# A change to a kernel

A Trainium2 kernel in raw Bass. Each change is traced through the code before it is run; then its result is given, and at the end why.

## The inputs

From the reference program:

~~~python
kernel_name = 'mk_seq_postln_d1_jaxref_r8_2d0934'
~~~

The reference program's inputs, by name, type and shape:

~~~text
L0_attn_x: float32 [8, 512, 128]
L0_attn_qkv_w: float32 [384, 128]
L0_attn_qkv_b: float32 [384]
L0_attn_proj_w: float32 [128, 128]
L0_attn_proj_b: float32 [128]
L0_ffn_gate_w: float32 [128, 16]
L0_ffn_gate_b: float32 [16]
L0_ffn_shared_wg: float32 [128, 64]
L0_ffn_shared_wu: float32 [128, 64]
L0_ffn_shared_wd: float32 [64, 128]
L0_ffn_experts_wg: float32 [16, 128, 64]
L0_ffn_experts_wu: float32 [16, 128, 64]
L0_ffn_experts_wd: float32 [16, 64, 128]
~~~

## The kernel

This version passes the check below. Parts that the changes do not touch are left out, as marked.

~~~python
from contextlib import ExitStack
import numpy as np
import concourse.bass as bass
from concourse import mybir
F32 = mybir.dt.float32
F32R = mybir.dt.float32r
BF16 = mybir.dt.bfloat16
U32 = mybir.dt.uint32
ALU = mybir.AluOpType
ACT = mybir.ActivationFunctionType
AX = mybir.AxisListType
B, N, C = 8, 512, 128
H, HD = 16, 8
W = 32
G, HG = 4, 4
SB = N // W
T, SBT = N // 128, 128 // W
E, FF = 16, 64
NC_ = E // 2 + 1
EPS = 1e-5
SCALE = HD ** -0.5
# ... lines 22 to 39 stand in the diff
    with ctx:
        def sb(name, shape, dt=F32):
            return ctx.enter_context(nc.sbuf_tensor(name, shape, dt))
        def pb(name, shape):
            return ctx.enter_context(nc.psum_tensor(name, shape, F32))
# ... lines 45 to 51 stand in the diff
        q_bias = sb("q_bias", [128, 1])
        ramp = sb("ramp", [128, E])
        masked = sb("masked", [128, G, W])
        wqkv = sb("wqkv", [128, 3 * C])
# ... lines 56 to 62 stand in the diff
        gw = sb("gw", [128, E])
        gw_hi, gw_lo = sb("gw_hi", [128, E], F32R), sb("gw_lo", [128, E], F32R)
        wd = sb("wd", [128, E // 2, C])
        wd_sh = sb("wd_sh", [FF, C])
        xin = sb("xin", [128, T, C])
        xtin = sb("xtin", [128, N])
        xt4 = sb("xt4", [128, SB, HG, W])
        xb = sb("xb", [128, T, C])
        qk = sb("qk", [128, 2, N])
        rest = sb("rest", [128, 2, N])
        parts = sb("parts", [128, PARTS, 2, N], BF16)
        q_stack = sb("q_stack", [ROWS, H, N], BF16)
        k_stack = sb("k_stack", [ROWS, H, N], BF16)
        vbd = sb("vbd", [128, SB, G, HG, HD + 1])
        sf = sb("sf", [128, 2, G, SBT, W])
        mx = sb("mx", [128, 2, G * SBT])
        px = sb("px", [128, 2, G * SBT * W])
        pt = sb("pt", [128, 2, G, SBT, W])
        p_own = sb("p_own", [128, 2, G, SBT, W])
        p_prev = sb("p_prev", [128, 2, G, SBT, W])
        rden = sb("rden", [128, H])
        on = sb("on", [128, T, H, HD])
        ot = sb("ot", [128, N])
        y1 = sb("y1", [128, T, C])
# ... lines 87 to 114 stand in the diff
        const_act = sem("const_act")
        xt_in = sem("xt_in")
        x_in = sem("x_in")
        xb_done = sem("xb_done")
        q_mm, q_out = sem("q_mm"), sem("q_out")
        rest_done = sem("rest_done")
        part0_done, part1_done, part2_done = sem("part0_done"), sem("part1_done"), sem("part2_done")
        parts_out = sem("parts_out")
        stack_in = sem("stack_in")
        k_mm, k_out = sem("k_mm"), sem("k_out")
        v_mm, v_out = sem("v_mm"), sem("v_out")
# ... lines 126 to 129 left out
        sub_done = sem("sub_done")
        exp_done = sem("exp_done")
        pt_done = sem("pt_done")
        own_done = sem("own_done")
        prev_done = sem("prev_done")
        pv_mm = sem("pv_mm")
        rden_done = sem("rden_done")
        on_done = sem("on_done")
# ... lines 138 to 154 stand in the diff
        gated = sem("gated")
# ... lines 156 to 171 stand in the diff
            work(B - 2, B - 1, None)
            work(B - 1, None, None)
# ... lines 174 to 180 stand in the diff
                if not is_first(b):
                    sp.wait_ge(k_mm, b)
                    apart(sp)
                sp.dma_start(xtin[:, :], batch_of(xt, b)).then_inc(xt_in, 16)
            def load_x(b):
                if not is_first(b):
                    sp.wait_ge(v_mm, 4 * b)
                    apart(sp)
                    sp.wait_ge(xb_done, b)
                    apart(sp)
                for h in range(HG):
                    sp.dma_start(xt4[:, :, h, :], batch_of(xt, b).rearrange("p (s w) -> p s w", w=W)).then_inc(x_in, 16)
# ... lines 193 to 226 stand in the diff
                if not is_first(b):
                    sp.wait_ge(stack_in, STACK * b)
                    apart(sp)
                sp.wait_ge(part2_done, b + 1)
                apart(sp)
                for a in range(2):
                    sp.dma_start(qk_dram[a].rearrange("n p t -> p n t"), parts[:, :, a, :]).then_inc(parts_out, 16)
            def stack(b):
                sp.wait_ge(parts_out, 32 * b + 32)
                apart(sp)
                if not is_first(b):
                    sp.wait_ge(sc_mm, 4 * b)
                    apart(sp)
                rows = qk_dram.rearrange("a n (d h) t -> a (n d) (h t)", h=H)
                for n in range(PARTS):
                    each = slice(n * PARTS * HD, (n + 1) * PARTS * HD)
                    sp.dma_start(k_stack[each, :, :].rearrange("p h t -> p (h t)"), rows[1]).then_inc(stack_in, 16)
                    for m in range(PARTS):
                        sp.dma_start(q_stack[each, :, :][m * HD:(m + 1) * HD].rearrange("p h t -> p (h t)"),
                                     rows[0, n * HD:(n + 1) * HD, :]).then_inc(stack_in, 16)
# ... lines 247 to 261 left out
            spread_gates(B - 3)
            store_parts(B - 1)
            stack(B - 1)
            store(B - 3)
            for b in (B - 2, B - 1):
                spread_gates(b)
                store(b)
            sp.wait_ge(out_dma, 16 * B)
# ... lines 270 to 290 stand in the diff
                                           ALU.add).then_inc(xb_done, 1)
                    elif step[0] == "scores":
                        t = step[1]
                        pool.wait_ge(max_done, 4 * ba + t + 1)
                        flat = sf[:, t % 2].rearrange("p g s w -> p (g s) w")
                        pool.tensor_tensor(flat, flat, mx[:, t % 2, :].rearrange("p (a w) -> p a w", w=1)
                                           .broadcast_to([128, G * SBT, W]), ALU.subtract).then_inc(sub_done, 1)
                    elif step[0] == "exp":
                        t = step[1]
                        pool.wait_ge(pt_done, 4 * ba + t + 1)
                        if not (first and t < 2):
                            pool.wait_ge(pv_mm, 4 * ba + t - 1)
# ... lines 303 to 332 stand in the diff
                    kind = step[0]
# ... lines 334 to 347 stand in the diff
                            act.wait_ge(gates_out, 16 * bf)
                        act.activation(gt[:, :], m1[0:E, :], ACT.Copy).then_inc(gt_out, 1)
                    elif kind == "qk":
                        act.wait_ge(q_mm, bp + 1)
                        if not first_pre:
                            act.wait_ge(rest_done, bp)
                        act.activation(qk[:, 0, :], m0[:, :], ACT.Identity, bias=q_bias[:, 0:1],
                                       scale=SCALE).then_inc(q_out, 1)
                        act.wait_ge(k_mm, bp + 1)
                        act.activation(qk[:, 1, :], m1[:, :], ACT.Identity, bias=bqkv[:, 1:2]).then_inc(k_out, 1)
                        act.wait_ge(q_out, bp + 1)
                        act.wait_ge(k_out, bp + 1)
                        if not first_pre:
                            act.wait_ge(parts_out, 32 * bp)
                        act.activation(parts[:, 0], qk[:, :, :], ACT.Copy).then_inc(part0_done, 1)
                    elif kind == "split":
                        act.wait_ge(rest_done, bp + 1)
                        act.activation(parts[:, 1], rest[:, :, :], ACT.Copy).then_inc(part1_done, 1)
                    elif kind == "scores":
                        t = step[1]
                        act.wait_ge(sc_mm, 4 * ba + t + 1)
                        act.activation(sf[:, t % 2], sc[:, :, :, W:2 * W], ACT.Copy).then_inc(own_out, 1)
                    elif kind == "exp":
                        t = step[1]
                        act.wait_ge(sub_done, 4 * ba + t + 1)
                        act.activation(px[:, t % 2, :], sf[:, t % 2].rearrange("p g s w -> p (g s w)"),
                                       ACT.Exp).then_inc(exp_done, 1)
# ... lines 375 to 392 stand in the diff
                    done[0] += 1
                    ins.then_inc(s, 1)
                    dve.wait_ge(s, per * b + done[0])
# ... lines 396 to 415 stand in the diff
                link = chain(route, 16, b)
                e, v, eq, key, s1, v2, s2, sel, gates = (rt[:, n] for n in range(9))
                m1_, k1, m2, k2, den, rd = (rs[:, n] for n in range(6))
                ramps = ramp[:, :].rearrange("p (a e) -> p a e", a=1).broadcast_to([128, T, E])
                link(dve.tensor_scalar(e, e, 1.0, None, ALU.add))
                link(dve.reciprocal(v, e))
                def pick(val, top, kmax, chosen):
                    link(dve.tensor_reduce(top, val, AX.X, ALU.max))
                    link(dve.tensor_tensor(eq, val, per_token(top), ALU.is_equal))
                    link(dve.tensor_tensor(key, eq, ramps, ALU.mult))
# ... lines 426 to 430 left out
                dve.tensor_tensor(den, m1_, m2, ALU.add)
                link(dve.tensor_tensor(sel, s1, s2, ALU.add))
                dve.reciprocal(rd, den)
                link(dve.tensor_tensor(eq, sel, v, ALU.mult))
                link(dve.tensor_tensor(gates, eq, per_token(rd), ALU.mult))
            def work(bf, ba, bp):
                for step in steps(bf is not None, ba is not None, bp is not None):
                    first, first_pre = is_first(ba), is_first(bp)
                    kind = step[0]
                    if kind == "up":
# ... lines 441 to 467 stand in the diff
                        apart(dve)
                        picks = pick_prev[:, :].rearrange("p (a c w) -> p a c w", a=1, c=1)
                        s0 = 1 if t == 0 else 0
                        if t == 0:
                            dve.copy_predicated(sf[:, 0, :, 0, :],
                                                pick_prev[:, :].rearrange("p (a w) -> p a w", a=1).broadcast_to([128, G, W]),
                                                masked[:, :, :])
                        dve.copy_predicated(sf[:, t % 2, :, s0:SBT, :], picks.broadcast_to([128, G, SBT - s0, W]),
                                            sc[:, :, s0:SBT, 0:W]).then_inc(fold_done, 1)
# ... lines 477 to 479 left out
                    elif kind == "exp":
# ... lines 481 to 486 left out
                        if not (first and t < 2):
                            dve.wait_ge(pv_mm, 4 * ba + t - 1)
                        dve.tensor_tensor(p_own[:, t % 2], pt[:, t % 2],
                                          alibi_own[:, :, :].rearrange("p g (a w) -> p g a w", a=1)
                                          .broadcast_to([128, G, SBT, W]), ALU.mult).then_inc(own_done, 1)
                    elif kind == "pv":
                        t = step[1]
                        dve.wait_ge(pv_mm, 4 * ba + t + 1)
                        dve.reciprocal(rden[:, :], pv[:, :, HD]).then_inc(rden_done, 1)
                        dve.wait_ge(rden_done, 4 * ba + t + 1)
                        dve.tensor_tensor(on[:, t, :, :], pv[:, :, 0:HD],
                                          rden[:, :].rearrange("p (h a) -> p h a", a=1).broadcast_to([128, H, HD]),
                                          ALU.mult).then_inc(on_done, 1)
                    elif kind == "proj":
                        dve.wait_ge(y_mm, ba + 1)
                        dve.wait_ge(xb_done, ba + 1)
                        dve.tensor_tensor(y1[:, :, :], m1[:, :].rearrange("p (t d) -> p t d", t=T), xb[:, :, :],
                                          ALU.add).then_inc(y_out, 1)
# ... lines 505 to 535 stand in the diff
                return pe.matmul(dst, w_lo, xh[:, :], start=False, stop=True)
            def work(bf, ba, bp):
                for step in steps(bf is not None, ba is not None, bp is not None):
                    first, first_pre = is_first(ba), is_first(bp)
                    kind = step[0]
                    if kind == "up":
                        j = step[1]
# ... lines 543 to 551 stand in the diff
                        if j == 0:
                            pe.wait_ge(hid_done, NC_ * bf + 1)
                            if not (is_first(bf)):
                                pe.wait_ge(y2_done, bf)
                        else:
                            pe.wait_ge(gated, (NC_ - 1) * bf + j)
                        rows = FF if j == 0 else 128
                        for t in range(T):
                            last = pe.matmul(pd[:, t, :], hid[0:rows, j, 128 * t:128 * (t + 1)],
                                             wd_sh[:, :] if j == 0 else wd[:, j - 1, :],
                                             start=(j == 0 and t == 0), stop=(j == NC_ - 1), skip_group_check=True)
                        last.then_inc(down_mm, 1)
# ... lines 564 to 577 stand in the diff
                            pe.wait_ge(k_out, bp + 1)
                        for t in range(T):
                            last = pe.transpose(m1[0:E, 128 * t:128 * (t + 1)], rt[:, 8, t, :], ident[:, :])
# ... lines 581 to 590 stand in the diff
                        r = step[1]
                        if r == 0:
                            pe.wait_ge(x_in, X_IN * bp + X_IN)
                        if r == 0 and ba is not None:
                            pe.wait_ge(ot_out, ba + 1)
                        elif r == 0:
                            pe.wait_ge(q_out, bp + 1)
                        elif r == 1 and ba is not None:
                            pe.wait_ge(y_out, ba + 1)
                        elif r == 1:
                            pe.wait_ge(k_out, bp + 1)
                        else:
                            pe.wait_ge(v_out, 4 * bp + r - 1)
                        for s in range(SBT):
                            last = pe.matmul((m0, m1)[r % 2][:, 128 * s:128 * (s + 1)],
                                             xt4[:, SBT * r + s].rearrange("p h w -> p (h w)"),
                                             wqkv[:, 2 * C:3 * C], start=True, stop=True)
                        last.then_inc(v_mm, 1)
                    elif kind == "scores":
# ... lines 610 to 613 left out
                        for g in range(G):
                            for s in range(SBT):
                                n = SBT * t + s
                                k0 = W if n == 0 else 0
                                for h in range(HG):
                                    last = pe.matmul(sc[W * h:W * (h + 1), g, s, k0:2 * W],
                                                     q_stack[:, HG * g + h, W * n:W * (n + 1)],
                                                     k_stack[:, HG * g + h, W * (n - 1) + k0:W * (n + 1)],
                                                     start=True, stop=True, tile_position=(0, W * h))
                        last.then_inc(sc_mm, 1)
                    elif kind == "pv":
                        t = step[1]
                        pe.wait_ge(own_done, 4 * ba + t + 1)
                        pe.wait_ge(prev_done, 4 * ba + t + 1)
                        if t == 0:
# ... lines 629 to 634 stand in the diff
                                dst = pv[W * s:W * (s + 1), HG * g:HG * (g + 1), :].rearrange("p h d -> p (h d)")
                                last = pe.matmul(dst, p_own[:, t % 2, g, s, :],
                                                 vbd[:, b_, g].rearrange("p h d -> p (h d)"),
                                                 start=True, stop=(b_ == 0), tile_position=(0, W * s))
                                if b_ > 0:
                                    last = pe.matmul(dst, p_prev[:, t % 2, g, s, :],
                                                     vbd[:, b_ - 1, g].rearrange("p h d -> p (h d)"),
                                                     start=False, stop=True, tile_position=(0, W * s))
                        last.then_inc(pv_mm, 1)
                    elif kind == "heads_t":
                        pe.wait_ge(on_done, 4 * ba + 4)
                        if bp is not None:
                            pe.wait_ge(q_out, bp + 1)
                        for t in range(T):
                            last = pe.transpose(m0[:, 128 * t:128 * (t + 1)],
                                                on[:, t].rearrange("p h d -> p (h d)"), ident[:, :])
                        last.then_inc(ot_mm, 1)
                    elif kind == "proj":
# ... lines 653 to 655 left out
                        elif bp is not None:
                            pe.wait_ge(k_out, bp + 1)
                        for t in range(T):
                            last = pe.matmul(m1[:, 128 * t:128 * (t + 1)], ot[:, 128 * t:128 * (t + 1)], wp[:, :],
                                             start=True, stop=True)
                        last.then_inc(y_mm, 1)
                    elif kind == "x1_t":
                        pe.wait_ge(ln1, 4 * ba + 4)
                        if bp is not None:
                            pe.wait_ge(v_out, 4 * bp + 3)
# ... lines 666 to 677 stand in the diff
    key = (p % W)[:, None, None]
    q = np.arange(W)[None, None, :]
    own = np.where(key <= q, np.exp(slopes[head] * (key - q)), 0.0)
# ... lines 681 to 687 stand in the diff
    a = {k.replace("L0_", ""): np.asarray(v) for k, v in inputs.items()}
    c = np.ascontiguousarray
    def experts(routed, shared):
        return c(np.concatenate([routed.transpose(1, 0, 2).reshape(C, E * FF), shared], axis=1))
    def qkv_rows(w):
        q_k = w[:2 * C].reshape(2, H, HD, -1).transpose(0, 2, 1, 3).reshape((2 * C,) + w.shape[1:])
        return np.concatenate([q_k, w[2 * C:]])
    data = dict(
        x=c(a["attn_x"]), xt=c(a["attn_x"].transpose(0, 2, 1)), wqkv_t=c(qkv_rows(a["attn_qkv_w"]).T),
        qkv_b=c(qkv_rows(a["attn_qkv_b"]).reshape(3, C).T), wp_t=c(a["attn_proj_w"].T), proj_b=c(a["attn_proj_b"]),
        gate_w=c(a["ffn_gate_w"]), gate_b=c(a["ffn_gate_b"]),
        w_gate=experts(a["ffn_experts_wg"], a["ffn_shared_wg"]),
        w_up=experts(a["ffn_experts_wu"], a["ffn_shared_wu"]),
        w_down=c(a["ffn_experts_wd"].reshape(E // 2, 128, C).transpose(1, 0, 2).reshape(128, -1)),
# ... lines 702 to 710 left out
~~~

## The check

Each version is built for the chip and then run in the instruction-level simulator with its race detector on. The run must end, and the outputs must be finite and agree with the reference within bounds. A version can fail by a data race, a semaphore race, a deadlock, NaN or inf, wrong values, a read of memory that it has not written, or a refusal by the build. The simulator fills memory that was never written with NaN and refuses most reads of bytes that still belong to an earlier tile. The race detector takes semaphore waits and drains, with what follows from them, as order. Queue order serves between TensorE's matmuls and transposes, except in the row-tile case below; on another engine it does not order a compute instruction's write after an earlier compute instruction's read, whatever the distance. It also counts as data races, when nothing orders them, two engines on one PSUM bank and 32-partition quadrant, reads included; two matmuls from different row tiles of one tiling mode into one bank and quadrant; and two Pool instructions in which different Q7 cores both read or both write the same 16 partitions, the cores being counted from each operand's start partition. A wait on an engine's compute instruction covers its earlier compute instructions. Most reads of SBUF or PSUM bytes last written under another tensor's name are refused, padding included.

## Change 1, to the kernel above

~~~diff
--- before.py
+++ after.py
@@ -22,18 +22,18 @@
 MASKED = -1e30
 PARTS = 3
 ROWS = PARTS * PARTS * HD
-TURN = [("route_a",), ("up", 0), ("qk",), ("scores", 0), ("route_b",), ("up", 1), ("split",), ("up", 2), ("exp", 0),
-        ("scores", 1), ("down", 0), ("up", 3), ("gate", 1), ("pv", 0), ("exp", 1), ("up", 4), ("gate", 2), ("scores", 2), ("down", 1), ("up", 5),
-        ("pv", 1), ("exp", 2), ("gate", 3), ("down", 2), ("scores", 3), ("up", 6), ("gate", 4), ("pv", 2), ("down", 3),
-        ("exp", 3), ("up", 7), ("gate", 5), ("down", 4), ("up", 8), ("gate", 6), ("down", 5), ("pv", 3), ("gate", 7), ("down", 6),
-        ("heads_t",), ("gate", 8), ("v", 0), ("proj",), ("down", 7), ("v", 1), ("down", 8),
-        ("v", 2), ("v", 3), ("x1_t",), ("out",), ("xb",)]
+TURN = [("scores", 0), ("route_a",), ("up", 0), ("qk",), ("up", 1), ("scores", 1), ("route_b",), ("up", 2), ("exp", 0),
+        ("split",), ("down", 0), ("pv", 0), ("up", 3), ("scores", 2), ("exp", 1), ("up", 4), ("pv", 1),
+        ("scores", 3), ("up", 5), ("exp", 2), ("gate", 1), ("down", 1), ("pv", 2), ("gate", 2), ("up", 6), ("exp", 3), ("gate", 3),
+        ("down", 2), ("pv", 3), ("gate", 4), ("down", 3), ("up", 7), ("heads_t",), ("gate", 5), ("down", 4), ("proj",),
+        ("gate", 6), ("up", 8), ("down", 5), ("v", 0), ("v", 1), ("gate", 7), ("down", 6), ("v", 2), ("gate", 8), ("down", 7), ("v", 3),
+        ("x1_t",), ("down", 8), ("out",), ("xb",)]
 FFN_STEPS = ("up", "gate", "down", "route_a", "route_b", "out")
 PRE_STEPS = ("qk", "split", "v", "xb")
 def steps(ffn, att, pre):
     return [s for s in TURN if (ffn if s[0] in FFN_STEPS else pre if s[0] in PRE_STEPS else att)]
 def build(nc, x, xt, wqkv_t, qkv_b, wp_t, proj_b, gate_w, gate_b, w_gate, w_up, w_down, w_down_sh,
-          ident_in, head_mask_in, pick_in, own_in, prev_in, ramp_in, out):
+          ident_in, pick_in, own_in, prev_in, ramp_in, out):
     gates_dram = nc.dram_tensor("gates_scratch", [E, N], F32, kind="Internal").ap()
     qk_dram = nc.dram_tensor("qk_parts", [2, PARTS, HD * H, N], BF16, kind="Internal").ap()
     ctx = ExitStack()
@@ -45,7 +45,6 @@
         def sem(name):
             return ctx.enter_context(nc.semaphore(name))
         ident = sb("ident", [128, 128])
-        head_mask = sb("head_mask", [128, 128])
         pick_prev = sb("pick_prev", [128, W], U32)
         alibi_own = sb("alibi_own", [128, G, W])
         alibi_prev = sb("alibi_prev", [128, G, W])
@@ -56,7 +55,8 @@
         bqkv = sb("bqkv", [128, 3])
         wp = sb("wp", [128, C])
         pbias = sb("pbias", [128, C])
-        gbias = sb("gbias", [E, 1])
+        gbias = sb("gbias", [1, E])
+        ones = sb("ones", [1, 128])
         WW = E * FF + FF
         wg_hi, wg_lo = sb("wg_hi", [128, WW], F32R), sb("wg_lo", [128, WW], F32R)
         wu_hi, wu_lo = sb("wu_hi", [128, WW], F32R), sb("wu_lo", [128, WW], F32R)
@@ -87,28 +87,31 @@
         x1 = sb("x1", [128, T, C])
         x1r = sb("x1r", [128, T, C])
         xh, xl = sb("xh", [128, N], F32R), sb("xl", [128, N], F32R)
-        lt = sb("lt", [E, N])
         rt = sb("rt", [128, 12, T, E])
         rs = sb("rs", [128, 8, T])
         gt = sb("gt", [E, N])
         gate_rows = sb("gate_rows", [128, E // 2, N])
         th = sb("th", [128, 2, N])
-        ga = sb("ga", [128, N])
+        ga = sb("ga", [128, 2, N])
         hid = sb("hid", [128, NC_, N])
         wg, wu = (hid[:, :, :].rearrange("p c n -> p (c n)")[:, n * WW:(n + 1) * WW] for n in range(2))
         stats = sb("stats", [128, T, 6])
-        mv = sb("mv", [128, T, 2])
-        rstd = sb("rstd", [128, T])
+        mv1, mv2 = sb("mv1", [128, T, 2]), sb("mv2", [128, T, 2])
+        rstd1, rstd2 = sb("rstd1", [128, T]), sb("rstd2", [128, T])
+        shift2 = sb("shift2", [128, T])
         minus_half = sb("minus_half", [128, T])
         y2 = sb("y2", [128, T, C])
         ob = sb("ob", [128, T, C])
         sc = pb("sc", [128, G, SBT, 2 * W])
-        pv = pb("pv", [128, H, HD + 1])
+        bank = pb("bank", [128, N])
+        pv = bank[:, 0:H * (HD + 1)].rearrange("p (h d) -> p h d", d=HD + 1)
+        logits = bank[:, N - T * E:N].rearrange("p (t e) -> p t e", e=E)
         m0 = pb("m0", [128, N])
         m1 = pb("m1", [128, N])
         pg = pb("pg", [128, N])
         pu = pb("pu", [128, N])
         pd = pb("pd", [128, T, C])
+        qkv_in = sem("qkv_in")
         const_in = sem("const_in")
         const_dve = sem("const_dve")
         const_pool = sem("const_pool")
@@ -138,17 +141,16 @@
         ot_mm, ot_out = sem("ot_mm"), sem("ot_out")
         y_mm, y_out = sem("y_mm"), sem("y_out")
         ln1 = sem("ln1")
-        rstd1, rstd2 = sem("rstd1"), sem("rstd2")
+        rstd1_done, rstd2_done = sem("rstd1_done"), sem("rstd2_done")
         x1t_mm = sem("x1t_mm")
         xh_out, xl_out = sem("xh_out"), sem("xl_out")
         x1r_done = sem("x1r_done")
-        lg_mm, lg_out = sem("lg_mm"), sem("lg_out")
-        lt_mm, ez_out = sem("lt_mm"), sem("ez_out")
+        logit_mm, ez_out = sem("logit_mm"), sem("ez_out")
         route = sem("route")
         gt_mm, gt_out = sem("gt_mm"), sem("gt_out")
         gates_out = sem("gates_out")
-        gates_in = sem("gates_in")
-        up_mm = sem("up_mm")
+        gates_in = (sem("gates_in_first"), sem("gates_in_second"))
+        gate_mm, up_mm = sem("gate_mm"), sem("up_mm")
         tanh_out = sem("tanh_out")
         ga_done = sem("ga_done")
         hid_done = sem("hid_done")
@@ -156,16 +158,19 @@
         down_mm = sem("down_mm")
         y2_done = sem("y2_done")
         ln2 = sem("ln2")
+        ob_done = sem("ob_done")
         out_dma = sem("out_dma")
         X_IN = 16 * (HG + 1)
+        CONST_IN = 16 * 13
         STACK = 16 * 4 * PARTS
         block = ctx.enter_context(nc.Block())
         def apart(eng):
             eng.nop(nofuse=True)
         def is_first(b):
             return isinstance(b, int) and b == 0
-        def turns(eng, work):
+        def turns(eng, work, start_up):
             work(None, None, 0)
+            start_up()
             work(None, 0, 1)
             with eng.Fori(0, B - 2) as i:
                 work(i, i + 1, i + 2)
@@ -174,7 +179,7 @@
         @block.sync
         def _(sp):
             for dst, src in ((wqkv[:, :], wqkv_t), (bqkv[:, :], qkv_b)):
-                sp.dma_start(dst, src).then_inc(const_in, 16)
+                sp.dma_start(dst, src).then_inc(qkv_in, 16)
             def batch_of(dram, b):
                 return dram[b, :, :] if isinstance(b, int) else dram[bass.ds(b, 1), :, :].rearrange("b r c -> (b r) c")
             def load_xt(b):
@@ -193,34 +198,36 @@
                 sp.dma_start(xin[:, :, :], batch_of(x, b).rearrange("(t p) d -> p t d", p=128)).then_inc(x_in, 16)
             load_xt(0)
             load_x(0)
-            for dst, src in ((ident[:, :], ident_in), (head_mask[:, :], head_mask_in),
-                             (pick_prev[:, :], pick_in),
+            for dst, src in ((ident[:, :], ident_in), (pick_prev[:, :], pick_in),
                              (alibi_own[:, :, :], own_in.rearrange("p (g w) -> p g w", g=G)),
                              (alibi_prev[:, :, :], prev_in.rearrange("p (g w) -> p g w", g=G)),
                              (pbias[:, :], proj_b.rearrange("(a n) -> a n", a=1).broadcast_to([128, C])),
-                             (wp[:, :], wp_t), (gw[:, :], gate_w), (wg, w_gate), (wu, w_up),
-                             (gbias[:, :], gate_b.rearrange("(n a) -> n a", a=1)),
-                             (ramp[:, :], ramp_in),
-                             (wd[:, :, :], w_down.rearrange("p (c d) -> p c d", d=C)),
+                             (wp[:, :], wp_t), (gw[:, :], gate_w),
+                             (gbias[:, :], gate_b.rearrange("(a n) -> a n", a=1)), (ramp[:, :], ramp_in)):
+                sp.dma_start(dst, src).then_inc(const_in, 16)
+            for dst, src in ((wg, w_gate), (wu, w_up), (wd[:, :, :], w_down.rearrange("p (c d) -> p c d", d=C)),
                              (wd_sh[:, :], w_down_sh)):
                 sp.dma_start(dst, src).then_inc(const_in, 16)
             def spread_gates(b):
                 sp.wait_ge(gt_out, b + 1)
                 apart(sp)
                 if not (isinstance(b, int) and b == 0):
-                    sp.wait_ge(gates_in, 32 * b)
-                    apart(sp)
+                    for half in gates_in:
+                        sp.wait_ge(half, 32 * b)
+                        apart(sp)
                     sp.wait_ge(gated, (NC_ - 1) * b)
                     apart(sp)
                 sp.dma_start(gates_dram, gt[:, :]).then_inc(gates_out, 16)
                 sp.wait_ge(gates_out, 16 * b + 16)
                 apart(sp)
-                for e in range(2):
-                    sp.dma_start(gate_rows[FF * e:FF * (e + 1), :, :],
-                                 gates_dram.rearrange("(c e) n -> e c n", e=2)[e:e + 1, :, :]
-                                 .broadcast_to([FF, E // 2, N])).then_inc(gates_in, 16)
+                for half in range(2):
+                    c = half * E // 4
+                    for e in range(2):
+                        sp.dma_start(gate_rows[FF * e:FF * (e + 1), c:c + E // 4, :],
+                                     gates_dram.rearrange("(c e) n -> e c n", e=2)[e:e + 1, c:c + E // 4, :]
+                                     .broadcast_to([FF, E // 4, N])).then_inc(gates_in[half], 16)
             def store(b):
-                sp.wait_ge(ln2, 4 * b + 4)
+                sp.wait_ge(ob_done, b + 1)
                 apart(sp)
                 sp.dma_start(batch_of(out, b).rearrange("(t p) d -> p t d", p=128), ob[:, :, :]).then_inc(out_dma, 16)
             def store_parts(b):
@@ -270,21 +277,24 @@
             apart(sp)
         @block.gpsimd
         def _(pool):
+            pool.memset(vbd[:, :, :, :, :], 0.0).then_inc(const_pool, 1)
+            pool.memset(ones[:, :], 1.0).then_inc(const_pool, 1)
             pool.memset(masked[:, :, :], MASKED).then_inc(const_pool, 1)
-            pool.memset(vbd[:, :, :, :, HD:HD + 1], 1.0).then_inc(const_pool, 1)
             pool.memset(minus_half[:, :], -0.5).then_inc(const_pool, 1)
-            pool.wait_ge(const_pool, 3)
-            pool.wait_ge(const_in, 16 * 16)
+            pool.wait_ge(const_pool, 4)
             for h in range(HG):
-                pool.tensor_copy(vbd[:, :, :, h, HD:HD + 1].rearrange("p s g a -> p (s g) a"),
-                                 head_mask[:, h * HD:h * HD + 1].rearrange("p (s a) -> p s a", s=1)
-                                 .broadcast_to([128, SB * G, 1])).then_inc(const_pool, 1)
+                pool.memset(vbd[W * h:W * (h + 1), :, :, h, HD:HD + 1].rearrange("p s g a -> p (s g) a"), 1.0)\
+                    .then_inc(const_pool, 1)
+            def start_up():
+                pool.wait_ge(const_in, CONST_IN)
             def work(bf, ba, bp):
                 for step in steps(bf is not None, ba is not None, bp is not None):
                     first, first_pre = is_first(ba), is_first(bp)
                     if step[0] == "xb":
                         pool.wait_ge(x_in, X_IN * bp + X_IN)
-                        if not first_pre:
+                        if first_pre:
+                            pool.wait_ge(const_in, CONST_IN)
+                        else:
                             pool.wait_ge(y_out, bp)
                         pool.tensor_tensor(xb[:, :, :], xin[:, :, :],
                                            pbias[:, :].rearrange("p (a d) -> p a d", a=1).broadcast_to([128, T, C]),
@@ -303,30 +313,37 @@
                         pool.tensor_tensor(p_prev[:, t % 2], pt[:, t % 2],
                                            alibi_prev[:, :, :].rearrange("p g (a w) -> p g a w", a=1)
                                            .broadcast_to([128, G, SBT, W]), ALU.mult).then_inc(prev_done, 1)
-                    elif step[0] == "route_a":
-                        pool.wait_ge(ln1, 4 * bf + 4)
-                        if not (is_first(bf)):
-                            pool.wait_ge(y2_done, bf)
-                        apart(pool)
-                        pool.tensor_copy(x1r[:, :, :], x1[:, :, :]).then_inc(x1r_done, 1)
+                    elif step[0] == "qk":
+                        pool.wait_ge(part0_done, bp + 1)
+                        pool.tensor_tensor(rest[:, :, :], qk[:, :, :], parts[:, 0], ALU.subtract).then_inc(rest_done, 1)
+                    elif step[0] == "split":
+                        pool.wait_ge(part1_done, bp + 1)
+                        pool.tensor_tensor(parts[:, 2], rest[:, :, :], parts[:, 1], ALU.subtract).then_inc(part2_done, 1)
                     elif step[0] == "gate":
                         j = step[1]
-                        pool.wait_ge(gates_in, 32 * bf + 32)
+                        pool.wait_ge(gates_in[0 if j <= E // 4 else 1], 32 * bf + 32)
                         pool.wait_ge(hid_done, NC_ * bf + j + 1)
                         pool.tensor_tensor(hid[:, j, :], hid[:, j, :], gate_rows[:, j - 1, :],
                                            ALU.mult).then_inc(gated, 1)
-                    elif step[0] in ("proj", "out"):
-                        s, done, b = (ln1, rstd1, ba) if step[0] == "proj" else (ln2, rstd2, bf)
-                        pool.wait_ge(s, 4 * b + 3)
-                        pool.tensor_tensor(rstd[:, :], rstd[:, :], minus_half[:, :], ALU.pow).then_inc(done, 1)
-            turns(pool, work)
+                    elif step[0] == "proj":
+                        pool.wait_ge(ln1, 4 * ba + 3)
+                        pool.tensor_tensor(rstd1[:, :], rstd1[:, :], minus_half[:, :], ALU.pow).then_inc(rstd1_done, 1)
+                    elif step[0] == "out":
+                        pool.wait_ge(ln2, 4 * bf + 4)
+                        pool.tensor_tensor(rstd2[:, :], rstd2[:, :], minus_half[:, :], ALU.pow).then_inc(rstd2_done, 1)
+                        pool.wait_ge(rstd2_done, 2 * bf + 1)
+                        pool.tensor_tensor(shift2[:, :], shift2[:, :], rstd2[:, :], ALU.mult).then_inc(rstd2_done, 1)
+            turns(pool, work, start_up)
         @block.scalar
         def _(act):
-            act.wait_ge(const_in, 16 * 16)
-            act.activation(wg_hi[:, :], wg, ACT.Copy).then_inc(const_act, 1)
-            act.activation(wu_hi[:, :], wu, ACT.Copy).then_inc(const_act, 1)
-            act.activation(gw_hi[:, :], gw[:, :], ACT.Copy).then_inc(const_act, 1)
+            act.wait_ge(qkv_in, 32)
             act.wait_ge(const_dve, 1)
+            act.wait_ge(const_pool, 8)
+            def start_up():
+                act.wait_ge(const_in, CONST_IN)
+                act.activation(gw_hi[:, :], gw[:, :], ACT.Copy).then_inc(const_act, 1)
+                act.activation(wg_hi[:, :], wg, ACT.Copy).then_inc(const_act, 1)
+                act.activation(wu_hi[:, :], wu, ACT.Copy).then_inc(const_act, 1)
             def work(bf, ba, bp):
                 for step in steps(bf is not None, ba is not None, bp is not None):
                     first, first_pre = is_first(ba), is_first(bp)
@@ -334,14 +351,15 @@
                     if kind == "up":
                         j = step[1]
                         rows = FF if j == 0 else 128
-                        act.wait_ge(up_mm, NC_ * bf + j + 1)
+                        act.wait_ge(gate_mm, NC_ * bf + j + 1)
                         act.activation(th[0:rows, j % 2, :], pg[0:rows, :], ACT.Tanh, scale=0.5).then_inc(tanh_out, 1)
                     elif kind == "route_a":
-                        act.wait_ge(lg_mm, bf + 1)
-                        act.activation(lt[:, :], m1[0:E, :], ACT.Identity, bias=gbias[:, 0:1]).then_inc(lg_out, 1)
-                        act.wait_ge(lt_mm, bf + 1)
-                        act.activation(rt[:, 0, :, :].rearrange("p t e -> p (t e)"), m0[:, 0:T * E], ACT.Exp,
-                                       scale=-1.0).then_inc(ez_out, 1)
+                        act.wait_ge(logit_mm, bf + 1)
+                        act.activation(rt[:, 0, :, :], logits, ACT.Exp, scale=-1.0).then_inc(ez_out, 1)
+                        act.wait_ge(ln1, 4 * bf + 4)
+                        if not is_first(bf):
+                            act.wait_ge(y2_done, bf)
+                        act.activation(x1r[:, :, :], x1[:, :, :], ACT.Copy, scale=2.0).then_inc(x1r_done, 1)
                     elif kind == "route_b":
                         act.wait_ge(gt_mm, bf + 1)
                         if not (is_first(bf)):
@@ -375,18 +393,39 @@
                     elif kind == "heads_t":
                         act.wait_ge(ot_mm, ba + 1)
                         act.activation(ot[:, :], m0[:, :], ACT.Identity, bias=bqkv[:, 2:3]).then_inc(ot_out, 1)
+                    elif kind == "v":
+                        r = step[1]
+                        act.wait_ge(v_mm, 4 * bp + r + 1)
+                        if ba is not None and r == 0:
+                            act.wait_ge(pv_mm, 4 * bp)
+                        for h in range(HG):
+                            mine = slice(W * h, W * (h + 1))
+                            last = act.activation(
+                                vbd[mine, SBT * r:SBT * (r + 1), :, h, 0:HD].rearrange("p s g d -> p (s g) d"),
+                                (m0, m1)[r % 2][mine, :].rearrange("p (a h d) -> p a h d", h=HG, d=HD)[:, :, h, :], ACT.Copy)
+                        last.then_inc(v_out, 1)
+                    elif kind == "out":
+                        act.wait_ge(rstd2_done, 2 * bf + 2)
+                        if not is_first(bf):
+                            act.wait_ge(out_dma, 16 * bf)
+                        for t in range(T):
+                            last = act.activation(ob[:, t, :], y2[:, t, :], ACT.Identity, scale=rstd2[:, t:t + 1],
+                                                  bias=shift2[:, t:t + 1])
+                        last.then_inc(ob_done, 1)
                     elif kind == "x1_t":
                         act.wait_ge(x1t_mm, ba + 1)
                         act.activation(xh[:, :], m0[:, :], ACT.Copy).then_inc(xh_out, 1)
-            turns(act, work)
+            turns(act, work, start_up)
         @block.vector
         def _(dve):
-            dve.wait_ge(const_in, 16 * 16)
+            dve.wait_ge(qkv_in, 32)
             dve.tensor_scalar(q_bias[:, :], bqkv[:, 0:1], SCALE, None, ALU.mult).then_inc(const_dve, 1)
-            dve.wait_ge(const_act, 3)
-            for lo, w, hi in ((wg_lo, wg, wg_hi), (wu_lo, wu, wu_hi), (gw_lo, gw[:, :], gw_hi)):
-                dve.tensor_tensor(lo[:, :], w, hi[:, :].bitcast(F32), ALU.subtract).then_inc(const_dve, 1)
-            dve.wait_ge(const_pool, 1)
+            def start_up():
+                dve.wait_ge(const_in, CONST_IN)
+                dve.wait_ge(const_pool, 8)
+                for n, (lo, w, hi) in enumerate(((gw_lo, gw[:, :], gw_hi), (wg_lo, wg, wg_hi), (wu_lo, wu, wu_hi))):
+                    dve.wait_ge(const_act, n + 1)
+                    dve.tensor_tensor(lo[:, :], w, hi[:, :].bitcast(F32), ALU.subtract).then_inc(const_dve, 1)
             def chain(s, per, b):
                 done = [0]
                 def link(ins, alone=False):
@@ -396,20 +435,14 @@
                     if alone:
                         apart(dve)
                 return link
-            def layer_norm(s, rs_done, src, dst, b):
-                link = chain(s, 4, b)
+            def mean_and_variance(link, src, mv, var):
                 for t in range(T):
                     last = dve.bn_stats(stats[:, t, :], src[:, t, :])
                 link(last, alone=True)
                 for t in range(T):
                     last = dve.bn_aggr(mv[:, t, :], stats[:, t, :])
                 link(last)
-                link(dve.tensor_scalar(rstd[:, :], mv[:, :, 1], EPS, None, ALU.add))
-                dve.wait_ge(rs_done, b + 1)
-                for t in range(T):
-                    last = dve.tensor_scalar(dst[:, t, :], src[:, t, :], mv[:, t, 0:1], rstd[:, t:t + 1],
-                                             ALU.subtract, ALU.mult)
-                link(last)
+                link(dve.tensor_scalar(var[:, :], mv[:, :, 1], EPS, None, ALU.add))
             def per_token(v):
                 return v.rearrange("p (t a) -> p t a", a=1).broadcast_to([128, T, E])
             def router(b):
@@ -441,27 +474,19 @@
                         j = step[1]
                         rows = FF if j == 0 else 128
                         dve.wait_ge(tanh_out, NC_ * bf + j + 1)
-                        dve.scalar_tensor_tensor(out=ga[0:rows, :], in0=th[0:rows, j % 2, :], scalar=1.0,
+                        if j > 1:
+                            dve.wait_ge(hid_done, NC_ * bf + j - 1)
+                        elif j == 0 and not is_first(bf):
+                            dve.wait_ge(hid_done, NC_ * bf)
+                        dve.scalar_tensor_tensor(out=ga[0:rows, j % 2, :], in0=th[0:rows, j % 2, :], scalar=1.0,
                                                  in1=pg[0:rows, :], op0=ALU.add, op1=ALU.mult).then_inc(ga_done, 1)
                         dve.wait_ge(ga_done, NC_ * bf + j + 1)
-                        dve.scalar_tensor_tensor(out=hid[0:rows, j, :], in0=ga[0:rows, :], scalar=0.5,
+                        dve.wait_ge(up_mm, NC_ * bf + j + 1)
+                        dve.scalar_tensor_tensor(out=hid[0:rows, j, :], in0=ga[0:rows, j % 2, :], scalar=0.5,
                                                  in1=pu[0:rows, :], op0=ALU.mult, op1=ALU.mult).then_inc(hid_done, 1)
                     elif kind == "route_a":
                         dve.wait_ge(ez_out, bf + 1)
                         router(bf)
-                    elif kind == "qk":
-                        dve.wait_ge(part0_done, bp + 1)
-                        dve.tensor_tensor(rest[:, :, :], qk[:, :, :], parts[:, 0], ALU.subtract).then_inc(rest_done, 1)
-                    elif kind == "split":
-                        dve.wait_ge(part1_done, bp + 1)
-                        dve.tensor_tensor(parts[:, 2], rest[:, :, :], parts[:, 1], ALU.subtract).then_inc(part2_done, 1)
-                    elif kind == "v":
-                        r = step[1]
-                        dve.wait_ge(v_mm, 4 * bp + r + 1)
-                        m = (m0, m1)[r % 2]
-                        dve.tensor_tensor(vbd[:, SBT * r:SBT * (r + 1), :, :, 0:HD].rearrange("p s g h d -> p (s g h) d"),
-                                          m[:, :].rearrange("p (a d) -> p a d", d=HD),
-                                          head4[:, :].rearrange("p (a d) -> p a d", d=HD), ALU.mult).then_inc(v_out, 1)
                     elif kind == "scores":
                         t = step[1]
                         dve.wait_ge(own_out, 4 * ba + t + 1)
@@ -505,31 +530,34 @@
                         dve.wait_ge(y_out, ba + 1)
                         if not first:
                             dve.wait_ge(x1r_done, ba)
-                        layer_norm(ln1, rstd1, y1, x1, ba)
+                        link = chain(ln1, 4, ba)
+                        mean_and_variance(link, y1, mv1, rstd1)
+                        dve.wait_ge(rstd1_done, ba + 1)
+                        for t in range(T):
+                            last = dve.tensor_scalar(x1[:, t, :], y1[:, t, :], mv1[:, t, 0:1], rstd1[:, t:t + 1],
+                                                     ALU.subtract, ALU.mult)
+                        link(last)
                     elif kind == "x1_t":
                         dve.wait_ge(xh_out, ba + 1)
                         dve.tensor_tensor(xl[:, :], m0[:, :], xh[:, :].bitcast(F32), ALU.subtract).then_inc(xl_out, 1)
                     elif kind == "out":
                         dve.wait_ge(down_mm, NC_ * bf + NC_)
                         dve.wait_ge(x1r_done, bf + 1)
-                        dve.scalar_tensor_tensor(out=y2[:, :, :], in0=x1r[:, :, :], scalar=2.0, in1=pd[:, :, :],
-                                                 op0=ALU.mult, op1=ALU.add).then_inc(y2_done, 1)
+                        if not is_first(bf):
+                            dve.wait_ge(ob_done, bf)
+                        dve.tensor_tensor(y2[:, :, :], x1r[:, :, :], pd[:, :, :], ALU.add).then_inc(y2_done, 1)
                         dve.wait_ge(y2_done, bf + 1)
-                        if not (is_first(bf)):
-                            dve.wait_ge(out_dma, 16 * bf)
-                        layer_norm(ln2, rstd2, y2, ob, bf)
-            head4 = sb("head4", [128, SBT * 128])
-            for s in range(SBT):
-                last = dve.tensor_copy(head4[:, 128 * s:128 * (s + 1)], head_mask[:, :])
-            last.then_inc(const_dve, 1)
-            dve.wait_ge(const_dve, 5)
-            turns(dve, work)
+                        link = chain(ln2, 4, bf)
+                        mean_and_variance(link, y2, mv2, rstd2)
+                        link(dve.tensor_scalar(shift2[:, :], mv2[:, :, 0], -1.0, None, ALU.mult))
+            turns(dve, work, start_up)
         @block.tensor
         def _(pe):
-            pe.wait_ge(const_in, 16 * 16)
-            pe.wait_ge(const_pool, 7)
-            pe.wait_ge(const_act, 3)
-            pe.wait_ge(const_dve, 5)
+            pe.wait_ge(qkv_in, 32)
+            def start_up():
+                pe.wait_ge(const_in, CONST_IN)
+                pe.wait_ge(const_pool, 8)
+                pe.wait_ge(const_dve, 4)
             def split_matmul(dst, w_hi, w_lo, start=True, stop=True):
                 pe.matmul(dst, w_hi, xh[:, :], start=True, stop=False)
                 pe.matmul(dst, w_hi, xl[:, :], start=False, stop=False)
@@ -543,9 +571,11 @@
                         pe.wait_ge(xh_out, bf + 1)
                         pe.wait_ge(xl_out, bf + 1)
                         if not (is_first(bf) and j == 0):
+                            pe.wait_ge(ga_done, NC_ * bf + j)
+                        c0, c1 = (E * FF, E * FF + FF) if j == 0 else (128 * (j - 1), 128 * j)
+                        split_matmul(pg[0:c1 - c0, :], wg_hi[:, c0:c1], wg_lo[:, c0:c1]).then_inc(gate_mm, 1)
+                        if not (is_first(bf) and j == 0):
                             pe.wait_ge(hid_done, NC_ * bf + j)
-                        c0, c1 = (E * FF, E * FF + FF) if j == 0 else (128 * (j - 1), 128 * j)
-                        split_matmul(pg[0:c1 - c0, :], wg_hi[:, c0:c1], wg_lo[:, c0:c1])
                         split_matmul(pu[0:c1 - c0, :], wu_hi[:, c0:c1], wu_lo[:, c0:c1]).then_inc(up_mm, 1)
                     elif kind == "down":
                         j = step[1]
@@ -564,14 +594,14 @@
                     elif kind == "route_a":
                         pe.wait_ge(xh_out, bf + 1)
                         pe.wait_ge(xl_out, bf + 1)
-                        if ba is not None:
-                            pe.wait_ge(v_out, 4 * bf + 8)
-                        split_matmul(m1[0:E, :], gw_hi[:, :], gw_lo[:, :]).then_inc(lg_mm, 1)
-                        pe.wait_ge(lg_out, bf + 1)
-                        apart(pe)
+                        pe.wait_ge(on_done, 4 * bf + 4)
                         for t in range(T):
-                            last = pe.transpose(m0[:, E * t:E * (t + 1)], lt[:, 128 * t:128 * (t + 1)], ident[0:E, 0:E])
-                        last.then_inc(lt_mm, 1)
+                            xt_hi, xt_lo = (v[:, 128 * t:128 * (t + 1)] for v in (xh, xl))
+                            pe.matmul(logits[:, t, :], ones[:, :], gbias[:, :], start=True, stop=False)
+                            pe.matmul(logits[:, t, :], xt_hi, gw_hi[:, :], start=False, stop=False)
+                            pe.matmul(logits[:, t, :], xt_hi, gw_lo[:, :], start=False, stop=False)
+                            last = pe.matmul(logits[:, t, :], xt_lo, gw_hi[:, :], start=False, stop=True)
+                        last.then_inc(logit_mm, 1)
                     elif kind == "route_b":
                         pe.wait_ge(route, 16 * bf + 16)
                         if bp is not None:
@@ -581,10 +611,10 @@
                         last.then_inc(gt_mm, 1)
                     elif kind == "qk":
                         pe.wait_ge(xt_in, 16 * bp + 16)
+                        if ba is not None:
+                            pe.wait_ge(v_out, 4 * bp)
                         if bf is not None:
-                            pe.wait_ge(ez_out, bf + 1)
-                        elif ba is not None:
-                            pe.wait_ge(v_out, 4 * bp)
+                            pe.wait_ge(xl_out, bf + 1)
                         pe.matmul(m0[:, :], wqkv[:, 0:C], xtin[:, :], start=True, stop=True).then_inc(q_mm, 1)
                         pe.matmul(m1[:, :], wqkv[:, C:2 * C], xtin[:, :], start=True, stop=True).then_inc(k_mm, 1)
                     elif kind == "v":
@@ -629,6 +659,8 @@
                             pe.wait_ge(v_out, 4 * ba + 4)
                         if not (first and t == 0):
                             pe.wait_ge(on_done, 4 * ba + t)
+                        if t == 0 and bf is not None:
+                            pe.wait_ge(ez_out, bf + 1)
                         for s in range(SBT):
                             b_ = SBT * t + s
                             for g in range(G):
@@ -666,12 +698,10 @@
                         for t in range(T):
                             last = pe.transpose(m0[:, 128 * t:128 * (t + 1)], x1[:, t, :], ident[:, :])
                         last.then_inc(x1t_mm, 1)
-            turns(pe, work)
+            turns(pe, work, start_up)
 def constants():
     p = np.arange(128)
     ident = np.eye(128, dtype=np.float32)
-    cols = np.arange(128)
-    head_mask = ((p[:, None] // W) == (cols[None, :] // HD) % HG).astype(np.float32)
     pick = (np.arange(W)[None, :] > (p[:, None] % W)).astype(np.uint32)
     slopes = (2.0 ** -0.5) ** np.arange(1, H + 1)
     head = np.arange(G)[None, :, None] * HG + (p // W)[:, None, None]
@@ -681,7 +711,7 @@
     prev = np.where(key > q, np.exp(slopes[head] * (key - W - q)), 0.0)
     ramp = np.broadcast_to(E - np.arange(E, dtype=np.float32), (128, E))
     f = lambda a: np.ascontiguousarray(a.reshape(128, -1).astype(np.float32))
-    return dict(ident=ident, head_mask=head_mask, pick=pick, own=f(own), prev=f(prev), ramp=f(ramp))
+    return dict(ident=ident, pick=pick, own=f(own), prev=f(prev), ramp=f(ramp))
 def kernel(**inputs):
     import concourse.bacc as bacc
     from concourse.bass_utils import run_bass_kernel_spmd
~~~

### Trace

1. Inventory, in diff order.
 - `TURN` is reordered and `head_mask_in` is dropped.
 - `gbias` becomes `[1, E]`; `ones` is new; `lt` is gone; `ga` is doubled.
 - `mv`/`rstd` are split in two and `shift2` is new.
 - `bank` holds `pv` and `logits`.
 - New semaphores: `qkv_in`, `gate_mm`, `ob_done`, two `gates_in`, `logit_mm`, `CONST_IN`.
 - `start_up` runs after the first pre-only turn.
 - SP constants are regrouped and `spread_gates` is halved.
 - Pool clears `vbd`, sets the ones column by memset, and takes over the two split subtractions.
 - ACT takes `x1r`, `v` and the final normalisation into `ob`.
 - DVE loses those steps, except `x1r`, which was Pool's. PE computes logits directly per token, and its waits change.

2. Start-up counts. The SP lists give 9 + 4 = 13 DMAs on `const_in`, so 208 = `CONST_IN`. `qkv_in` gets 2 DMAs = 32. Pool increments `const_pool` 4 + 4 = 8, matching every wait for 8. ACT gives `const_act` 3, and DVE waits 1, 2, 3 in the order gw, wg, wu, the order ACT issues. `const_dve` is 1 + 3 = 4, matching PE. Nothing else increments these, so no wait can be met by another increment.

3. First turn `work(None, None, 0)`. It runs only qk, split, v and xb. PE needs `wqkv` (`qkv_in`). ACT needs `q_bias` (`const_dve` 1) and a cleared `vbd` (`const_pool` 8). Pool xb needs `pbias`, and the branch `if first_pre` waits `CONST_IN`. All bytes are written before being read.

4. Pool memsets of `vbd`. The four slices start at partitions 0, 32, 64, 96, so cores 0 and 1 write each. Do they clash with the full memset, done by other cores? `pool.wait_ge(const_pool, 4)` separates them, and the slices are mutually disjoint. Values: head h gets 1.0 on partitions 32h..32h+31, which is what `head_mask[:, h*HD]` held.

5. ACT v. The output is `[32, 16, 8]`, since strides s=144 and g=36 merge. The input of 512 columns as (a h d) gives a=16 with a=4s+g. They match. Off-block values stay zero from the memset. At r=0, `pv_mm` 4·bp covers all reads by the previous batch. m0/m1 reuse waits on `v_out`, once per r.

6. Pool rest and parts. Does Pool overwrite `rest` while its own older split still reads it? Pool waits `part0_done` bp+1; ACT issued that after `parts_out` 32·bp, which followed `part2_done` bp. Closed through SP. `qk` is rewritten after `rest_done` bp. The second subtraction waits `part1_done`, which follows `rest_done`. `parts[:, 1]` and `parts[:, 2]` are likewise behind `parts_out`.

7. Reordered attention. DVE and ACT scores 1 now precede exp 0. Can ACT scores 2 overwrite `sf[0]` while exp 0 reads it? PE runs pv 0 before scores 2, and pv 0 waits `own_done`, which follows that exp. So `sc_mm` 4ba+3 carries the order. Scores 3 comes after pv 1. The next batch's scores 0 and 1 come after pv 2 and pv 3. `px[0]` at exp 2: `max_done` for scores 2 follows DVE exp 0. `mx` is ordered by the same path. exp 2 waits `pv_mm` 4ba+1, and pv 0 is earlier in the list. Lines 610-613 and 481-486 are left out; the paths traced here do not need them.

8. Shared `bank`. `pv` uses columns 0..143 and `logits` 448..511. PE route_a waits `on_done` 4bf+4, so DVE has finished reading bf's `pv`. pv 0 waits `ez_out` bf+1, so ACT has finished reading logits. Do start flags destroy partial sums? The PSUM page of the Trainium skill says `first_mm` clears bits over the bank and the quadrants written. Each logits group of four matmuls finishes before the next starts, and each pv group is also closed in sequence. PSUM banks: sc 2 plus six singles = 8.

9. Logits operands. `ones [1,128]` against `gbias [1,16]` gives `[128,16]`. `xh` slices `[128,128]` against `gw_hi [128,16]` are both F32R. Output partitions are tokens, as `rt[:, 0, t, e]` wants. The K=1 matmul sits at row 0 and the others span all rows, so they are not different row tiles of one mode.

10. Removed wait in route_a on `v_out` 4bf+8. In `work(B-2, B-1, None)`, PE route_b writes m1 without a `k_out` wait, while v 3 of the last batch was read from m1. Is that read ordered? The reader is now ACT. PE waits `route` 16bf+16, DVE got there after `ez_out`, and that ACT instruction follows ACT's v 3. A wait on an engine's compute instruction covers its earlier compute instructions, so it closes. In the last turn the m1 reader is DVE's y1, which precedes the router on DVE.

11. m0 at qk. The last readers are v 2 (`v_out` 4bp), ACT xh and DVE xl (`xl_out` bf+1). With bf None there was no x1_t. heads_t with bp None follows up's wait on `xl_out`.

12. FFN. `pg` for j waits `ga_done` 9bf+j, covering both the tanh and DVE readers; `pu` waits `hid_done`. For `ga[j%2]`, j=2 waits `hid_done` 9bf+1, j=8 waits 9bf+7, and j=0 of the next batch waits 9bf. j=1 is covered by the wait at j=0. `hid` rewriting waits `up_mm`, after PE's earlier downs. `wg` and `wu` inside `hid` are read before PE passes `const_dve` 4.

13. Gates. Each half gets two DMAs, 32 per batch. j=1..4 use rows 0..3 and semaphore 0; j=5..8 use rows 4..7 and semaphore 1. SP waits for both halves before reusing `gates_dram`, and for `gated` before overwriting rows.

14. Normalisation. `ln1` has 3 links, then Pool's pow, then link 4. `ln2` has 3 + shift2 = 4, and Pool waits 4bf+4. `rstd2_done` goes 2bf+1, 2bf+2; ACT waits the second. DVE waits `ob_done` bf before rewriting y2, hence before rstd2 and shift2. ACT waits `out_dma` 16bf before `ob`. The result is y2·rstd − mean·rstd. `x1r` carries 2·x1, so the plain add is right; ACT waits `y2_done` bf before rewriting it.

15. Progress. Each compute engine follows the same list, and each printed wait names the same step, an earlier one, or a previous turn. SP's loop body, lines 247-261, is left out; the tail has spread, store_parts, stack, store, which fits the new list. gate 1 needs only route_b and the spread. SBUF shrinks: `lt`, `head4` and `head_mask` outweigh the second `ga` half and `ones`.

16. No fault was found. The riskiest access is PE's m1 write in route_b when bp is None, closed by `ez_out` and `route` because ACT now reads v. Next is the `sf` reuse, closed by pv preceding scores t on PE. The forecast is a pass, with some doubt left by the unprinted lines.

Verdict before the run: it passes the check (chance of passing: 83 in 100).

### Result

The version passed the check.

## Why change 1 passed

A near version failed with a semaphore race:

~~~text
SemaphoreRace: Pool (I-3470) waits for semaphore $149 gates_in >= 32, which can be met by SP (I-161) (incremented it to 16), SP (I-162) (incremented it to 32) and also by SP (I-163) (incremented it to 48), SP (I-164) (incremented it to 64): on hardware the wait may pass after either.
~~~

From that version to this one:

~~~diff
--- before.py
+++ after.py
@@ -150,5 +150,5 @@
         gt_mm, gt_out = sem("gt_mm"), sem("gt_out")
         gates_out = sem("gates_out")
-        gates_in = sem("gates_in")
+        gates_in = (sem("gates_in_first"), sem("gates_in_second"))
         gate_mm, up_mm = sem("gate_mm"), sem("up_mm")
         tanh_out = sem("tanh_out")
@@ -213,6 +213,7 @@
                 apart(sp)
                 if not (isinstance(b, int) and b == 0):
-                    sp.wait_ge(gates_in, 64 * b)
-                    apart(sp)
+                    for half in gates_in:
+                        sp.wait_ge(half, 32 * b)
+                        apart(sp)
                     sp.wait_ge(gated, (NC_ - 1) * b)
                     apart(sp)
@@ -220,9 +221,10 @@
                 sp.wait_ge(gates_out, 16 * b + 16)
                 apart(sp)
-                for c in range(0, E // 2, E // 4):
+                for half in range(2):
+                    c = half * E // 4
                     for e in range(2):
                         sp.dma_start(gate_rows[FF * e:FF * (e + 1), c:c + E // 4, :],
                                      gates_dram.rearrange("(c e) n -> e c n", e=2)[e:e + 1, c:c + E // 4, :]
-                                     .broadcast_to([FF, E // 4, N])).then_inc(gates_in, 16)
+                                     .broadcast_to([FF, E // 4, N])).then_inc(gates_in[half], 16)
             def store(b):
                 sp.wait_ge(ob_done, b + 1)
@@ -320,5 +322,5 @@
                     elif step[0] == "gate":
                         j = step[1]
-                        pool.wait_ge(gates_in, 64 * bf + (32 if j <= E // 4 else 64))
+                        pool.wait_ge(gates_in[0 if j <= E // 4 else 1], 32 * bf + 32)
                         pool.wait_ge(hid_done, NC_ * bf + j + 1)
                         pool.tensor_tensor(hid[:, j, :], hid[:, j, :], gate_rows[:, j - 1, :],
~~~

The easiest place to break was the early release of `gate_rows`. The change splits the spread into two halves of two DMAs each, so that `gate` 1 to 4 can start on the first half.

The near version put all four DMAs on one `gates_in`, and Pool waited for `64 * bf + 32`. Its message says the wait for 32 can be met by I-161 and I-162, and also by I-163 and I-164. From the loop order, the last two are likely the second half.

The DMA page of the Trainium skill supplies the rule. DMAs in flight need not complete in issue order, and two that share a semaphore can fill each other's count. Pool could therefore multiply by rows 0 to 3 before they landed.

Here `.then_inc(gates_in[half], 16)` gives each half its own semaphore. Only two DMAs per batch, 2 × 16 = 32, can raise it. Pool's `gates_in[0 if j <= E // 4 else 1], 32 * bf + 32` thus needs the full count of exactly the half that it reads. Before reissue, SP runs `for half in gates_in: sp.wait_ge(half, 32 * b)`, so the next batch cannot contribute early.

The simulator pass covers this version only; the chip outcome is not run.

The trace in hindsight. The forecast was right. Step 13 decided it: two DMAs and 32 per half, rows 0..3 on the first semaphore and 4..7 on the second, and SP waiting for both. It did not say why one shared count would fail, and step 16 named the m1 and `sf` accesses as riskier.

Step 1 lists `CONST_IN` among the new semaphores; it is a constant, 16 * 13.

Step 5 is false in "m0/m1 reuse waits on `v_out`, once per r". In its v step PE waits for `v_out` only at r = 2 and 3; r = 0 waits for `ot_out` or `q_out`, and r = 1 for `y_out` or `k_out`.

Step 7 rested partly on left-out lines for `px`, `mx` and `max_done`, and step 15 on SP's unprinted loop body. Step 7 is thus wrong that its paths do not need lines 481-486: the order from ACT's exp to `own_done` passes through `pt`, which DVE writes in lines that are not printed. Step 15 is wrong that gate 1 needs only route_b and the spread: it also waits for `hid_done` 9bf+2, from up 1, which is earlier in the list. The pass settles both doubts for the simulator.

To carry over. When a change splits a transfer so that a consumer can start on part of it, check that every increment of the partial wait's semaphore that the wait does not count, from the other part or from a reissue, is ordered after that wait or after the increments that it counts.
